# A change to a kernel

A Trainium2 kernel in Tile for eight cores. Each change is traced through the code before it is run; then its result is given, and at the end why.

## The inputs

From the reference program:

~~~python
kernel_name = 'mk_adj_resnorm_d2_adj_r2_1bdeec'
~~~

The reference program's inputs, by name, type and shape, before any split over the cores:

~~~text
x: bfloat16 [32, 256, 128]
adj: bfloat16 [32, 256, 256]
L0_gnn_w_se: bfloat16 [3, 128]
L0_gnn_b_se: bfloat16 [3]
L0_gnn_conv1_w: bfloat16 [128, 128, 1]
L0_gnn_bn1_g: bfloat16 [128]
L0_gnn_bn1_b: bfloat16 [128]
L0_gnn_bn1_m: bfloat16 [128]
L0_gnn_bn1_v: bfloat16 [128]
L0_gnn_conv2_w: bfloat16 [128, 128, 17]
L0_gnn_bn2_g: bfloat16 [128]
L0_gnn_bn2_b: bfloat16 [128]
L0_gnn_bn2_m: bfloat16 [128]
L0_gnn_bn2_v: bfloat16 [128]
L0_gnn_w_msg: bfloat16 [128, 128]
L0_gnn_b_msg: bfloat16 [128]
L0_gnn_w_ih: bfloat16 [384, 256]
L0_gnn_b_ih: bfloat16 [384]
L0_gnn_w_hh: bfloat16 [384, 128]
L0_gnn_b_hh: bfloat16 [384]
L1_gnn_eps: bfloat16 [1]
L1_gnn_W1: bfloat16 [128, 256]
L1_gnn_b1: bfloat16 [256]
L1_gnn_W2: bfloat16 [256, 128]
L1_gnn_b2: bfloat16 [128]
~~~

## The kernel

This version passes the check below.

~~~python
import numpy as np
import concourse.bass as bass
import concourse.tile as tile
from concourse import mybir
from concourse.libnrt import PhysicalAddress
from concourse.replica_groups import get_dma_mask_from_physical, logical_to_physical_core_id
BF = mybir.dt.bfloat16
F32 = mybir.dt.float32
AF = mybir.ActivationFunctionType
OP = mybir.AluOpType
EPS = 1e-5
NB = 4
P = 128
NT = 9
def input_shard_spec():
    eight = ("core_a", "core_b", "hbm")
    return {"x": (eight, None, None), "adj": (eight, None, None)}
def _dist_masks():
    m = np.zeros((P, 8), np.float32)
    for p in range(P):
        t = (p % 32) // 3
        if t == 0:
            m[p, 0], m[p, 4] = 1, 2
        elif t == 1:
            m[p, 1], m[p, 7] = 1, -1
        elif t == 2:
            m[p, 2], m[p, 7] = 1, -1
        elif t == 3:
            m[p, 3], m[p, 5] = 1, -1
        elif t == 4:
            m[p, 3], m[p, 6] = 1, -1
    return m
def kernel(tc: tile.TileContext, ins: dict, outs: list) -> None:
    nc = tc.nc
    pe, act, dve, pool, sp = nc.tensor, nc.scalar, nc.vector, nc.gpsimd, nc.sync
    out = outs[0][:]
    ins = {k: v[:] for k, v in ins.items()}
    with (
        tc.sbuf_pool(name="sb", bufs=1) as sb,
        tc.sbuf_pool(name="wk", bufs=2) as wk,
        tc.psum_pool(name="ps", bufs=8) as ps,
    ):
        def bank(dt=F32, cols=None):
            return ps.tile([P, cols or (512 if dt == F32 else 1024)], dt, name="bank", tag="bank")
        x_nat = sb.tile([P, NB, 2, P], BF, name="x_nat")
        adj_nat = sb.tile([P, NB, 2, 256], BF, name="adj_nat")
        c2_nat = sb.tile([P, P, 17], BF, name="c2_nat")
        c1_nat = sb.tile([P, P], BF, name="c1_nat")
        wmsg_nat = sb.tile([P, P], BF, name="wmsg_nat")
        wih_nat = sb.tile([P, 3, 256], BF, name="wih_nat")
        whh_nat = sb.tile([P, 3, P], BF, name="whh_nat")
        w1 = sb.tile([P, 256], BF, name="w1")
        w2 = sb.tile([P, 2, P], BF, name="w2")
        wse_nat = sb.tile([3, P], BF, name="wse_nat")
        vec_a = sb.tile([8, P], BF, name="vec_a")
        vec_b = sb.tile([8, P], BF, name="vec_b")
        bmsg = sb.tile([1, P], BF, name="bmsg")
        b2_bc = sb.tile([P, P], BF, name="b2_bc")
        eps_bc = sb.tile([P, 1], BF, name="eps_bc")
        masks = sb.tile([P, 8], F32, name="masks")
        masks_dram = nc.inline_tensor(_dist_masks(), name="dist_masks")
        xv = ins["x"].rearrange("b (p j) d -> p b j d", j=2)
        av = ins["adj"].rearrange("b (p j) m -> p b j m", j=2)
        sp.dma_start(out=x_nat[:, 0:2], in_=xv[:, 0:2])
        act.dma_start(out=c1_nat[:], in_=ins["L0_gnn_conv1_w"].rearrange("o i k -> o (i k)"))
        sp.dma_start(out=x_nat[:, 2:4], in_=xv[:, 2:4])
        act.dma_start(out=c2_nat[:], in_=ins["L0_gnn_conv2_w"])
        for i, n in enumerate(("bn1_g", "bn1_b", "bn1_m", "bn1_v", "bn2_g", "bn2_b", "bn2_m", "bn2_v")):
            (sp if i % 2 else pool).dma_start(out=vec_a[i : i + 1, :], in_=ins["L0_gnn_" + n].unsqueeze(0))
        sp.dma_start(out=wse_nat[:], in_=ins["L0_gnn_w_se"])
        sp.dma_start(out=wmsg_nat[:], in_=ins["L0_gnn_w_msg"])
        sp.dma_start(out=bmsg[:], in_=ins["L0_gnn_b_msg"].unsqueeze(0))
        sp.dma_start(out=masks[:], in_=masks_dram[:, :])
        sp.dma_start(out=adj_nat[:, 0:2], in_=av[:, 0:2])
        sp.dma_start(out=adj_nat[:, 2:4], in_=av[:, 2:4])
        sp.dma_start(out=wih_nat[:], in_=ins["L0_gnn_w_ih"].rearrange("(g p) c -> p g c", p=P))
        sp.dma_start(out=whh_nat[:], in_=ins["L0_gnn_w_hh"].rearrange("(g p) c -> p g c", p=P))
        pool.dma_start(out=vec_b[0:3, :], in_=ins["L0_gnn_b_ih"].rearrange("(g p) -> g p", p=P))
        pool.dma_start(out=vec_b[3:6, :], in_=ins["L0_gnn_b_hh"].rearrange("(g p) -> g p", p=P))
        pool.dma_start(out=vec_b[6:8, :], in_=ins["L1_gnn_b1"].rearrange("(g p) -> g p", p=P))
        pool.dma_start(out=eps_bc[:], in_=ins["L1_gnn_eps"].unsqueeze(0).partition_broadcast(P))
        sp.dma_start(out=w1[:], in_=ins["L1_gnn_W1"])
        sp.dma_start(out=w2[:], in_=ins["L1_gnn_W2"].rearrange("(k p) d -> p k d", p=P))
        pool.dma_start(out=b2_bc[:], in_=ins["L1_gnn_b2"].unsqueeze(0).partition_broadcast(P))
        ident_f = sb.tile([P, P], F32, name="ident_f")
        ident = sb.tile([P, P], BF, name="ident")
        ones = sb.tile([1, P], BF, name="ones")
        dve.memset(ident_f[:], 0.0)
        pool.affine_select(
            out=ident_f[:], in_=ident_f[:], compare_op=OP.not_equal, fill=1.0, base=0,
            pattern=[[-1, P]], channel_multiplier=1,
        )
        dve.tensor_copy(ident[:], ident_f[:])
        dve.memset(ones[:], 1.0)
        mhalf = sb.tile([P, 8], F32, name="mhalf")
        dve.memset(mhalf[:], -0.5)
        hpad = sb.tile([P, 3, NB, 136], BF, name="hpad")
        pool.memset(hpad[:], 0.0)
        wse_rep = sb.tile([P, 32], BF, name="wse_rep")
        pool.memset(wse_rep[:], 0.0)
        every = sb.tile([P, NB, 8, 256], BF, name="every")
        pool.memset(every[:], 0.0)
        xT = sb.tile([P, NB, 2, P], BF, name="xT")
        for h in range(2):
            t = bank(BF)
            for k in range(4):
                b, j = 2 * h + k // 2, k % 2
                pe.transpose(t[:, k * P : (k + 1) * P], x_nat[:, b, j, :], ident[:])
            act.copy(xT[:, 2 * h : 2 * h + 2].rearrange("p b j n -> p (b j n)"), t[:, 0:512])
        c1T = sb.tile([P, P], BF, name="c1T")
        wmsgT = sb.tile([P, P], BF, name="wmsgT")
        t = bank(BF)
        pe.transpose(t[:, 0:P], c1_nat[:], ident[:])
        pe.transpose(t[:, P : 2 * P], wmsg_nat[:], ident[:])
        pe.transpose(t[:, 2 * P : 2 * P + 3], wse_nat[:], ident[0:3, 0:3])
        dve.tensor_copy(c1T[:], t[:, 0:P])
        dve.tensor_copy(wmsgT[:], t[:, P : 2 * P])
        dve.tensor_copy(
            wse_rep[:, 0:15].rearrange("p (r c) -> p r c", c=3),
            t[:, 2 * P : 2 * P + 3].unsqueeze(1).to_broadcast([P, 5, 3]),
        )
        bn = sb.tile([P, 2, 4], F32, name="bn")
        t = bank(BF)
        pe.transpose(t[:, 0:8], vec_a[:], ident[0:8, 0:8])
        dve.tensor_copy(bn[:].rearrange("p a b -> p (a b)"), t[:, 0:8])
        bns = sb.tile([P, 2, 1], F32, name="bns")
        bnt = sb.tile([P, 2, 1], F32, name="bnt")
        dve.tensor_scalar(bns[:], bn[:, :, 3:4], EPS, None, op0=OP.add)
        pool.tensor_tensor(bns[:, :, 0], bns[:, :, 0], mhalf[:, 0:2], op=OP.pow)
        dve.tensor_tensor(bns[:], bns[:], bn[:, :, 0:1], op=OP.mult)
        dve.tensor_tensor(bnt[:], bn[:, :, 2:3], bns[:], op=OP.mult)
        dve.tensor_tensor(bnt[:], bn[:, :, 1:2], bnt[:], op=OP.subtract)
        for h in range(2):
            t = bank()
            pe.matmul(t[:], c1T[:], xT[:, 2 * h : 2 * h + 2].rearrange("p b j n -> p (b j n)"), start=True, stop=True)
            tv = t[:].rearrange("p (b j n) -> p j b n", b=2, j=2)
            act.activation(
                hpad[:, 0:2, 2 * h : 2 * h + 2, 4:132], tv, AF.Relu, bias=bnt[:, 0, :], scale=bns[:, 0, :]
            )
            pool.tensor_tensor(
                hpad[:, 2, 2 * h : 2 * h + 2, 4:132], hpad[:, 0, 2 * h : 2 * h + 2, 4:132],
                hpad[:, 1, 2 * h : 2 * h + 2, 4:132], op=OP.add,
            )
        s_ps = bank()
        for b in range(NB):
            pe.matmul(
                s_ps[32 * b : 32 * b + 32, 0:256], wse_rep[:], xT[:, b].rearrange("p j n -> p (j n)"),
                start=True, stop=True,
            )
        sh = sb.tile([P, 256], BF, name="sh")
        q = sb.tile([P, 256], F32, name="q")
        qhi = sb.tile([P, 256], BF, name="qhi")
        qlo = sb.tile([P, 256], BF, name="qlo")
        tl = sb.tile([P, 256], F32, name="tl")
        tr = sb.tile([P, 256], F32, name="tr")
        L = sb.tile([P, 256], BF, name="L")
        R = sb.tile([P, 256], BF, name="R")
        dve.tensor_copy(sh[:], s_ps[:, 0:256])
        dve.tensor_tensor(q[:], sh[:], sh[:], op=OP.mult)
        dve.tensor_copy(qhi[:], q[:])
        dve.tensor_tensor(qlo[:], q[:], qhi[:], op=OP.subtract)
        mk = lambda i: masks[:, i : i + 1]
        pool.tensor_scalar(tl[:], sh[:], mk(0), mk(3), op0=OP.mult, op1=OP.add)
        pool.tensor_scalar(tr[:], sh[:], mk(4), mk(7), op0=OP.mult, op1=OP.add)
        dve.scalar_tensor_tensor(tl[:], qhi[:], mk(1), tl[:], op0=OP.mult, op1=OP.add)
        dve.scalar_tensor_tensor(L[:], qlo[:], mk(2), tl[:], op0=OP.mult, op1=OP.add)
        dve.scalar_tensor_tensor(tr[:], qhi[:], mk(5), tr[:], op0=OP.mult, op1=OP.add)
        dve.scalar_tensor_tensor(R[:], qlo[:], mk(6), tr[:], op0=OP.mult, op1=OP.add)
        A = sb.tile([P, NB, 2, 256], BF, name="A")
        for b in range(NB):
            t = bank()
            rows = slice(32 * b, 32 * b + 32)
            for i in range(2):
                pe.matmul(
                    t[:, 256 * i : 256 * i + 256], L[rows, i * P : (i + 1) * P], R[rows, :], start=True, stop=True,
                    tile_position=(32 * b, 0),
                )
            act.activation(A[:, b].rearrange("p i n -> p (i n)"), t[:], AF.Exp)
        adjT = sb.tile([P, NB, 2, 256], BF, name="adjT")
        AM = sb.tile([P, NB, 2, 256], BF, name="AM")
        for h in range(2):
            t = bank(BF)
            for bb in range(2):
                b = 2 * h + bb
                for i in range(2):
                    for j in range(2):
                        pe.transpose(
                            t[:, bb * 512 + i * 256 + j * P :][:, 0:P],
                            adj_nat[:, b, j, :].rearrange("p (q i) -> p i q", i=2)[:, i, :], ident[:],
                        )
            dve.tensor_copy(adjT[:, 2 * h : 2 * h + 2].rearrange("p b i n -> p (b i n)"), t[:])
            for bb in range(2):
                b = 2 * h + bb
                dve.tensor_tensor(AM[:, b], A[:, b], adjT[:, b], op=OP.mult)
        diag = sb.tile([P, P], BF, name="diag")
        e1 = sb.tile([P, 1], F32, name="e1")
        dve.tensor_scalar(e1[:], eps_bc[:], 1.0, None, op0=OP.add)
        dve.tensor_scalar(diag[:], ident_f[:], e1[:], None, op0=OP.mult)
        for b in range(NB):
            for i in range(2):
                blk = adjT[:, b, i, i * P : (i + 1) * P]
                pool.tensor_tensor(blk, blk, diag[:], op=OP.add)
        msg = sb.tile([P, NB, 2, P], BF, name="msg")
        xnmp = sb.tile([P, NB, 256], BF, name="xnmp")
        for h in range(2):
            t = bank()
            pe.matmul(
                t[:], ones[:], bmsg[:].unsqueeze(1).to_broadcast([1, 4, P]), start=True, stop=False,
            )
            for k in range(4):
                b, i = 2 * h + k // 2, k % 2
                pe.matmul(t[:, k * P : (k + 1) * P], xT[:, b, i, :], wmsgT[:], start=False, stop=k == 3)
            act.activation(msg[:, 2 * h : 2 * h + 2].rearrange("p b i e -> p (b i e)"), t[:], AF.Relu)
        E = sb.tile([P, NT, P], BF, name="E")
        D0 = sb.tile([P, NT, P], BF, name="D0")
        D1 = sb.tile([P, NT, P], BF, name="D1")
        O = sb.tile([P, 8, P], BF, name="O")
        for taps, dst in (((0, 2, 4, 6), E[:, 0:4]), ((8, 10, 12, 14, 16), E[:, 4:9]),
                          ((1, 3, 5, 7), O[:, 0:4]), ((9, 11, 13, 15), O[:, 4:8])):
            t = bank(BF)
            for n, k in enumerate(taps):
                pe.transpose(t[:, n * P : (n + 1) * P], c2_nat[:, :, k], ident[:])
            act.copy(dst.rearrange("p k o -> p (k o)"), t[:, 0 : len(taps) * P])
        dve.tensor_tensor(D0[:, 0:8], O[:], E[:, 0:8], op=OP.subtract)
        dve.tensor_scalar(D0[:, 8:9], E[:, 8:9], -1.0, None, op0=OP.mult)
        dve.tensor_tensor(D1[:, 1:9], O[:], E[:, 1:9], op=OP.subtract)
        dve.tensor_scalar(D1[:, 0:1], E[:, 0:1], -1.0, None, op0=OP.mult)
        wihT = sb.tile([P, 2, 3, P], BF, name="wihT")
        whhT = sb.tile([P, 3, P], BF, name="whhT")
        t = bank(BF)
        for c in range(2):
            for g in range(3):
                pe.transpose(t[:, (c * 3 + g) * P :][:, 0:P], wih_nat[:, g, c * P : (c + 1) * P], ident[:])
        act.copy(wihT[:].rearrange("p c g o -> p (c g o)"), t[:, 0 : 6 * P])
        t = bank(BF)
        for g in range(3):
            pe.transpose(t[:, g * P : (g + 1) * P], whh_nat[:, g, :], ident[:])
        pe.transpose(t[:, 3 * P : 3 * P + 8], vec_b[:], ident[0:8, 0:8])
        dve.tensor_copy(whhT[:].rearrange("p g o -> p (g o)"), t[:, 0 : 3 * P])
        vb = sb.tile([P, 8], F32, name="vb")
        dve.tensor_copy(vb[:], t[:, 3 * P : 3 * P + 8])
        brz = sb.tile([P, 2], F32, name="brz")
        dve.tensor_tensor(brz[:], vb[:, 0:2], vb[:, 3:5], op=OP.add)
        dve.tensor_scalar(brz[:, 1:2], brz[:, 1:2], -1.0, None, op0=OP.mult)
        for h in range(2):
            t = bank()
            for bb in range(2):
                b = 2 * h + bb
                for i in range(2):
                    pe.matmul(
                        t[:, bb * 256 : bb * 256 + 256], msg[:, b, i, :], AM[:, b, i, :], start=i == 0, stop=i == 1
                    )
            dve.tensor_copy(xnmp[:, 2 * h : 2 * h + 2].rearrange("p b n -> p (b n)"), t[:])
        x2 = sb.tile([P, NB, 256], BF, name="x2")
        pool.tensor_scalar(x2[:], xT[:].rearrange("p b j n -> p b (j n)"), 2.0, 0.0, op0=OP.mult, op1=OP.add)
        outt = sb.tile([P, NB, 2, P], BF, name="outt")
        def layer_norm(srcs, dsts, nblk):
            st = wk.tile([P, nblk, 6], F32, name="st")
            mv = wk.tile([P, nblk, 2], F32, name="mv")
            rs = wk.tile([P, nblk], F32, name="rs")
            for k in range(nblk):
                dve.bn_stats(st[:, k, :], srcs(k))
                dve.bn_aggr(mv[:, k, :], st[:, k, :])
            dve.tensor_scalar(rs[:], mv[:, :, 1], EPS, None, op0=OP.add)
            pool.tensor_tensor(rs[:], rs[:], mhalf[:, 0:nblk], op=OP.pow)
            for k in range(nblk):
                dve.tensor_scalar(
                    dsts(k), srcs(k), mv[:, k, 0:1], rs[:, k : k + 1], op0=OP.subtract, op1=OP.mult
                )
        def gather(cc, every, outt, b):
            for arm in tc.SwitchCoreId([mybir.EngineType.Pool], n=128):
                r = arm.logical % 8
                first = arm.logical - r
                phys = [logical_to_physical_core_id(first + k) for k in range(8)]
                masks_in = [get_dma_mask_from_physical(p, phys[0]) for p in phys[1:]]
                root = PhysicalAddress.from_phys(phys[0])
                if r:
                    cc.remote_dma(
                        every[:, b, r, :], outt[:, b].rearrange("p j d -> p (j d)"), remote_sem=cc.sems[b],
                        pid=root.pnc, routing_id=root.rid, dma_engine_mask=masks_in[r - 1],
                    )
                else:
                    cc.wait_entry_barrier(synchronizes=[every[:, b]])
                    cc.wait_inc(cc.sems[b], sum(m.bit_count() for m in masks_in), acquire=[every[:, b]])
        with tc.collective(replica_groups=[list(range(8))], shared_outs=[every[:]], sems=NB) as cc:
            for h in range(2):
                bs = slice(2 * h, 2 * h + 2)
                flat = lambda a: a.rearrange("p b n -> p (b n)")
                m = bank()
                q0 = bank()
                for k in range(NT):
                    pe.matmul(m[:, 0:256], E[:, k, :], hpad[:, 2, bs, k : k + P], start=k == 0, stop=k == NT - 1)
                tm = wk.tile([P, 2, P], BF, name="tm")
                act.activation(
                    tm[:].rearrange("p b n -> p (b n)"), m[:, 0:256], AF.Identity, bias=bnt[:, 1, :], scale=bns[:, 1, :]
                )
                for j, D, src in ((0, D0, 1), (1, D1, 0)):
                    for k in range(NT):
                        pe.matmul(
                            q0[:, j * 256 : j * 256 + 256], D[:, k, :], hpad[:, src, bs, k : k + P],
                            start=k == 0, stop=k == NT - 1,
                        )
                u = wk.tile([P, 2, 2, P], BF, name="u")
                for b in range(2):
                    dve.tensor_tensor(
                        u[:, b], tm[:, b].unsqueeze(1).to_broadcast([P, 2, P]), xT[:, 2 * h + b], op=OP.add
                    )
                y = wk.tile([P, 2, 256], BF, name="y")
                qv = q0[:].rearrange("p (j b n) -> p b j n", j=2, b=2)
                for b in range(2):
                    dve.scalar_tensor_tensor(
                        y[:, b].rearrange("p (j n) -> p j n", j=2), qv[:, b], bns[:, 1, :], u[:, b],
                        op0=OP.mult, op1=OP.add,
                    )
                xc = wk.tile([P, 2, 256], BF, name="xc")
                dve.tensor_scalar(xc[:], y[:], 0.0, None, op0=OP.max)
                xTh = xT[:, bs].rearrange("p b j n -> p (b j n)")
                xnh = flat(xnmp[:, bs])
                xch = flat(xc[:])
                gh = bank()
                pe.matmul(gh[:], whhT[:, 2, :], xTh, start=True, stop=True)
                gr, gz, gn = bank(), bank(), bank()
                for g, t in ((0, gr), (1, gz)):
                    pe.matmul(t[:], whhT[:, g, :], xTh, start=True, stop=False)
                    pe.matmul(t[:], wihT[:, 1, g, :], xnh, start=False, stop=False)
                    pe.matmul(t[:], wihT[:, 0, g, :], xch, start=False, stop=True)
                pe.matmul(gn[:], wihT[:, 1, 2, :], xnh, start=True, stop=False)
                pe.matmul(gn[:], wihT[:, 0, 2, :], xch, start=False, stop=True)
                r = wk.tile([P, 512], BF, name="r")
                zc = wk.tile([P, 512], BF, name="zc")
                act.activation(r[:], gr[:], AF.Sigmoid, bias=brz[:, 0:1])
                act.activation(zc[:], gz[:], AF.Sigmoid, bias=brz[:, 1:2], scale=-1.0)
                un = wk.tile([P, 512], F32, name="un")
                dve.scalar_tensor_tensor(un[:], gh[:], vb[:, 5:6], r[:], op0=OP.add, op1=OP.mult)
                dve.tensor_tensor(un[:], gn[:], un[:], op=OP.add)
                nn = wk.tile([P, 512], BF, name="nn")
                act.activation(nn[:], un[:], AF.Tanh, bias=vb[:, 2:3])
                w = wk.tile([P, 512], BF, name="w")
                dve.tensor_tensor(w[:], xTh, nn[:], op=OP.subtract)
                dve.tensor_tensor(w[:], w[:], zc[:], op=OP.mult)
                v = wk.tile([P, 512], BF, name="v")
                dve.tensor_tensor(v[:], flat(x2[:, bs]), w[:], op=OP.subtract)
                t = bank(BF)
                for k in range(4):
                    pe.transpose(t[:, k * P : (k + 1) * P], v[:, k * P : (k + 1) * P], ident[:])
                x1 = wk.tile([P, 2, 2, P], BF, name="x1")
                layer_norm(
                    lambda k: t[:, k * P : (k + 1) * P], lambda k: x1[:, k // 2, k % 2, :], 4
                )
                x1b = wk.tile([P, 2, 2, P], F32, name="x1b")
                for k in range(4):
                    pool.tensor_tensor(x1b[:, k // 2, k % 2, :], x1[:, k // 2, k % 2, :], b2_bc[:], op=OP.add)
                ag = bank()
                for b in range(2):
                    for i in range(2):
                        pe.matmul(
                            ag[:, b * 256 : b * 256 + 256], x1[:, b, i, :], adjT[:, 2 * h + b, i, :],
                            start=i == 0, stop=i == 1,
                        )
                hT = wk.tile([P, 512], BF, name="hT")
                dve.tensor_copy(hT[:], ag[:])
                h1 = wk.tile([P, 2, 512], BF, name="h1")
                for k in range(2):
                    t1 = bank()
                    pe.matmul(t1[:], w1[:, k * P : (k + 1) * P], hT[:], start=True, stop=True)
                    if k == 0:
                        act.activation(h1[:, k, :], t1[:], AF.Relu, bias=vb[:, 6:7])
                    else:
                        dve.tensor_scalar(h1[:, k, :], t1[:], vb[:, 7:8], 0.0, op0=OP.add, op1=OP.max)
                o = bank()
                for n in range(4):
                    for k in range(2):
                        pe.matmul(
                            o[:, n * P : (n + 1) * P], h1[:, k, n * P : (n + 1) * P], w2[:, k, :],
                            start=k == 0, stop=k == 1,
                        )
                y2 = wk.tile([P, 4, P], F32, name="y2")
                dve.tensor_tensor(
                    y2[:].rearrange("p n d -> p (n d)"), o[:], x1b[:].rearrange("p b j d -> p (b j d)"), op=OP.add
                )
                layer_norm(lambda k: y2[:, k, :], lambda k: outt[:, 2 * h + k // 2, k % 2, :], 4)
                for b in (2 * h, 2 * h + 1):
                    gather(cc, every, outt, b)
            ov = out.rearrange("(r b) (p j) d -> b p r (j d)", b=NB, j=2)
            for b in range(NB):
                sp.dma_start(out=ov[b][:, 0, :], in_=outt[:, b].rearrange("p j d -> p (j d)"))
                sp.dma_start(out=ov[b][:, 1:8, :], in_=every[:, b, 1:8, :])
~~~

## The check

Each version is built for the chip and then run in the instruction-level simulator with its race detector on. The run must end, and the outputs must be finite and agree with the reference within bounds. A version can fail by a data race, a semaphore race, a deadlock, NaN or inf, wrong values, a read of memory that it has not written, or a refusal by the build. The simulator fills memory that was never written with NaN and refuses most reads of bytes that still belong to an earlier tile. Tile gives a tile its slot at its first write; tiles of one tag take their slots in the order in which the code first writes them, while other ready work may be reordered; a deadlock over slots is found when the kernel is built. The race detector takes semaphore waits and drains, with what follows from them, as order. Queue order serves between TensorE's matmuls and transposes, except in the row-tile case below; on another engine it does not order a compute instruction's write after an earlier compute instruction's read, whatever the distance. It also counts as data races, when nothing orders them, two engines on one PSUM bank and 32-partition quadrant, reads included; two matmuls from different row tiles of one tiling mode into one bank and quadrant; and two Pool instructions in which different Q7 cores both read or both write the same 16 partitions, the cores being counted from each operand's start partition. A wait on an engine's compute instruction covers its earlier compute instructions. Most reads of SBUF or PSUM bytes last written under another tensor's name are refused, padding included.

## Change 1, to the kernel above

~~~diff
--- before.py
+++ after.py
@@ -30,6 +30,8 @@
         elif t == 4:
             m[p, 3], m[p, 6] = 1, -1
     return m
+def _centering():
+    return (np.eye(P) - 1.0 / P).astype(np.float32)
 def kernel(tc: tile.TileContext, ins: dict, outs: list) -> None:
     nc = tc.nc
     pe, act, dve, pool, sp = nc.tensor, nc.scalar, nc.vector, nc.gpsimd, nc.sync
@@ -37,11 +39,34 @@
     ins = {k: v[:] for k, v in ins.items()}
     with (
         tc.sbuf_pool(name="sb", bufs=1) as sb,
-        tc.sbuf_pool(name="wk", bufs=2) as wk,
+        tc.sbuf_pool(name="wk", bufs=4) as wk,
         tc.psum_pool(name="ps", bufs=8) as ps,
     ):
-        def bank(dt=F32, cols=None):
-            return ps.tile([P, cols or (512 if dt == F32 else 1024)], dt, name="bank", tag="bank")
+        def bank(dt=F32):
+            return ps.tile([P, 512 if dt == F32 else 1024], dt, name="bank", tag="bank")
+        zeros = sb.tile([P, 512], BF, name="zeros")
+        dve.memset(zeros[:], 0.0)
+        ident_f = sb.tile([P, P], F32, name="ident_f")
+        ident = sb.tile([P, P], BF, name="ident")
+        pool.memset(ident_f[:], 0.0)
+        pool.affine_select(
+            out=ident_f[:], in_=ident_f[:], compare_op=OP.not_equal, fill=1.0, base=0,
+            pattern=[[-1, P]], channel_multiplier=1,
+        )
+        dve.tensor_copy(ident[:], ident_f[:])
+        cent2 = sb.tile([P, P], BF, name="cent2")
+        centm = sb.tile([P, P], BF, name="centm")
+        dve.tensor_scalar(cent2[:], ident_f[:], 2.0, -2.0 / P, op0=OP.mult, op1=OP.add)
+        dve.tensor_scalar(centm[:], ident_f[:], -1.0, 1.0 / P, op0=OP.mult, op1=OP.add)
+        ones = sb.tile([1, P], BF, name="ones")
+        dve.memset(ones[:], 1.0)
+        mhalf = sb.tile([P, 8], F32, name="mhalf")
+        dve.memset(mhalf[:], -0.5)
+        hpad = sb.tile([P, 3, NB, 136], BF, name="hpad")
+        dve.memset(hpad[:, :, :, 0:4], 0.0)
+        dve.memset(hpad[:, :, :, 132:136], 0.0)
+        wse_rep = sb.tile([P, 32], BF, name="wse_rep")
+        dve.memset(wse_rep[:], 0.0)
         x_nat = sb.tile([P, NB, 2, P], BF, name="x_nat")
         adj_nat = sb.tile([P, NB, 2, 256], BF, name="adj_nat")
         c2_nat = sb.tile([P, P, 17], BF, name="c2_nat")
@@ -52,25 +77,28 @@
         w1 = sb.tile([P, 256], BF, name="w1")
         w2 = sb.tile([P, 2, P], BF, name="w2")
         wse_nat = sb.tile([3, P], BF, name="wse_nat")
-        vec_a = sb.tile([8, P], BF, name="vec_a")
+        vec_a = [sb.tile([4, P], BF, name=f"vec_a{i}") for i in range(2)]
         vec_b = sb.tile([8, P], BF, name="vec_b")
         bmsg = sb.tile([1, P], BF, name="bmsg")
         b2_bc = sb.tile([P, P], BF, name="b2_bc")
         eps_bc = sb.tile([P, 1], BF, name="eps_bc")
         masks = sb.tile([P, 8], F32, name="masks")
         masks_dram = nc.inline_tensor(_dist_masks(), name="dist_masks")
+        every = sb.tile([P, NB, 8, 256], BF, name="every")
         xv = ins["x"].rearrange("b (p j) d -> p b j d", j=2)
         av = ins["adj"].rearrange("b (p j) m -> p b j m", j=2)
         sp.dma_start(out=x_nat[:, 0:2], in_=xv[:, 0:2])
-        act.dma_start(out=c1_nat[:], in_=ins["L0_gnn_conv1_w"].rearrange("o i k -> o (i k)"))
+        for i, n in enumerate(("v", "g", "m", "b")):
+            act.dma_start(out=vec_a[0][i : i + 1, :], in_=ins["L0_gnn_bn1_" + n].unsqueeze(0))
+        sp.dma_start(out=c1_nat[:], in_=ins["L0_gnn_conv1_w"].rearrange("o i k -> o (i k)"))
         sp.dma_start(out=x_nat[:, 2:4], in_=xv[:, 2:4])
-        act.dma_start(out=c2_nat[:], in_=ins["L0_gnn_conv2_w"])
-        for i, n in enumerate(("bn1_g", "bn1_b", "bn1_m", "bn1_v", "bn2_g", "bn2_b", "bn2_m", "bn2_v")):
-            (sp if i % 2 else pool).dma_start(out=vec_a[i : i + 1, :], in_=ins["L0_gnn_" + n].unsqueeze(0))
+        for i, n in enumerate(("v", "g", "m", "b")):
+            pool.dma_start(out=vec_a[1][i : i + 1, :], in_=ins["L0_gnn_bn2_" + n].unsqueeze(0))
         sp.dma_start(out=wse_nat[:], in_=ins["L0_gnn_w_se"])
+        sp.dma_start(out=c2_nat[:], in_=ins["L0_gnn_conv2_w"])
         sp.dma_start(out=wmsg_nat[:], in_=ins["L0_gnn_w_msg"])
+        sp.dma_start(out=masks[:], in_=masks_dram[:, :])
         sp.dma_start(out=bmsg[:], in_=ins["L0_gnn_b_msg"].unsqueeze(0))
-        sp.dma_start(out=masks[:], in_=masks_dram[:, :])
         sp.dma_start(out=adj_nat[:, 0:2], in_=av[:, 0:2])
         sp.dma_start(out=adj_nat[:, 2:4], in_=av[:, 2:4])
         sp.dma_start(out=wih_nat[:], in_=ins["L0_gnn_w_ih"].rearrange("(g p) c -> p g c", p=P))
@@ -82,71 +110,56 @@
         sp.dma_start(out=w1[:], in_=ins["L1_gnn_W1"])
         sp.dma_start(out=w2[:], in_=ins["L1_gnn_W2"].rearrange("(k p) d -> p k d", p=P))
         pool.dma_start(out=b2_bc[:], in_=ins["L1_gnn_b2"].unsqueeze(0).partition_broadcast(P))
-        ident_f = sb.tile([P, P], F32, name="ident_f")
-        ident = sb.tile([P, P], BF, name="ident")
-        ones = sb.tile([1, P], BF, name="ones")
-        dve.memset(ident_f[:], 0.0)
-        pool.affine_select(
-            out=ident_f[:], in_=ident_f[:], compare_op=OP.not_equal, fill=1.0, base=0,
-            pattern=[[-1, P]], channel_multiplier=1,
-        )
-        dve.tensor_copy(ident[:], ident_f[:])
-        dve.memset(ones[:], 1.0)
-        mhalf = sb.tile([P, 8], F32, name="mhalf")
-        dve.memset(mhalf[:], -0.5)
-        hpad = sb.tile([P, 3, NB, 136], BF, name="hpad")
-        pool.memset(hpad[:], 0.0)
-        wse_rep = sb.tile([P, 32], BF, name="wse_rep")
-        pool.memset(wse_rep[:], 0.0)
-        every = sb.tile([P, NB, 8, 256], BF, name="every")
-        pool.memset(every[:], 0.0)
+        t = bank()
+        for _ in range(7):
+            pe.matmul(t[:], zeros[:, 0:P], zeros[:], start=True, stop=True)
         xT = sb.tile([P, NB, 2, P], BF, name="xT")
+        xTb = xT[:].rearrange("p b j n -> p b (j n)")
         for h in range(2):
             t = bank(BF)
             for k in range(4):
                 b, j = 2 * h + k // 2, k % 2
                 pe.transpose(t[:, k * P : (k + 1) * P], x_nat[:, b, j, :], ident[:])
             act.copy(xT[:, 2 * h : 2 * h + 2].rearrange("p b j n -> p (b j n)"), t[:, 0:512])
+        bns, bnt = [], []
+        def batch_norm(i):
+            c = sb.tile([P, 4], F32, name=f"bn{i}")
+            s_ = sb.tile([P, 1], F32, name=f"bns{i}")
+            t_ = sb.tile([P, 1], F32, name=f"bnt{i}")
+            t = bank(BF)
+            pe.transpose(t[:, 0:4], vec_a[i][:], ident[0:4, 0:4])
+            dve.tensor_scalar(s_[:], t[:, 0:1], EPS, None, op0=OP.add)
+            pool.tensor_tensor(s_[:], s_[:], mhalf[:, 0:1], op=OP.pow)
+            dve.tensor_copy(c[:], t[:, 0:4])
+            dve.tensor_tensor(s_[:], s_[:], c[:, 1:2], op=OP.mult)
+            dve.tensor_tensor(t_[:], c[:, 2:3], s_[:], op=OP.mult)
+            dve.tensor_tensor(t_[:], c[:, 3:4], t_[:], op=OP.subtract)
+            bns.append(s_)
+            bnt.append(t_)
+        batch_norm(0)
         c1T = sb.tile([P, P], BF, name="c1T")
-        wmsgT = sb.tile([P, P], BF, name="wmsgT")
         t = bank(BF)
         pe.transpose(t[:, 0:P], c1_nat[:], ident[:])
-        pe.transpose(t[:, P : 2 * P], wmsg_nat[:], ident[:])
-        pe.transpose(t[:, 2 * P : 2 * P + 3], wse_nat[:], ident[0:3, 0:3])
         dve.tensor_copy(c1T[:], t[:, 0:P])
-        dve.tensor_copy(wmsgT[:], t[:, P : 2 * P])
-        dve.tensor_copy(
-            wse_rep[:, 0:15].rearrange("p (r c) -> p r c", c=3),
-            t[:, 2 * P : 2 * P + 3].unsqueeze(1).to_broadcast([P, 5, 3]),
-        )
-        bn = sb.tile([P, 2, 4], F32, name="bn")
-        t = bank(BF)
-        pe.transpose(t[:, 0:8], vec_a[:], ident[0:8, 0:8])
-        dve.tensor_copy(bn[:].rearrange("p a b -> p (a b)"), t[:, 0:8])
-        bns = sb.tile([P, 2, 1], F32, name="bns")
-        bnt = sb.tile([P, 2, 1], F32, name="bnt")
-        dve.tensor_scalar(bns[:], bn[:, :, 3:4], EPS, None, op0=OP.add)
-        pool.tensor_tensor(bns[:, :, 0], bns[:, :, 0], mhalf[:, 0:2], op=OP.pow)
-        dve.tensor_tensor(bns[:], bns[:], bn[:, :, 0:1], op=OP.mult)
-        dve.tensor_tensor(bnt[:], bn[:, :, 2:3], bns[:], op=OP.mult)
-        dve.tensor_tensor(bnt[:], bn[:, :, 1:2], bnt[:], op=OP.subtract)
         for h in range(2):
             t = bank()
             pe.matmul(t[:], c1T[:], xT[:, 2 * h : 2 * h + 2].rearrange("p b j n -> p (b j n)"), start=True, stop=True)
             tv = t[:].rearrange("p (b j n) -> p j b n", b=2, j=2)
             act.activation(
-                hpad[:, 0:2, 2 * h : 2 * h + 2, 4:132], tv, AF.Relu, bias=bnt[:, 0, :], scale=bns[:, 0, :]
+                hpad[:, 0:2, 2 * h : 2 * h + 2, 4:132], tv, AF.Relu, bias=bnt[0][:], scale=bns[0][:]
             )
-            pool.tensor_tensor(
+            dve.tensor_tensor(
                 hpad[:, 2, 2 * h : 2 * h + 2, 4:132], hpad[:, 0, 2 * h : 2 * h + 2, 4:132],
                 hpad[:, 1, 2 * h : 2 * h + 2, 4:132], op=OP.add,
             )
+        t = bank(BF)
+        pe.transpose(t[:, 0:3], wse_nat[:], ident[0:3, 0:3])
+        dve.tensor_copy(
+            wse_rep[:, 0:15].rearrange("p (r c) -> p r c", c=3), t[:, 0:3].unsqueeze(1).to_broadcast([P, 5, 3])
+        )
         s_ps = bank()
         for b in range(NB):
-            pe.matmul(
-                s_ps[32 * b : 32 * b + 32, 0:256], wse_rep[:], xT[:, b].rearrange("p j n -> p (j n)"),
-                start=True, stop=True,
-            )
+            pe.matmul(s_ps[32 * b : 32 * b + 32, 0:256], wse_rep[:], xTb[:, b], start=True, stop=True)
         sh = sb.tile([P, 256], BF, name="sh")
         q = sb.tile([P, 256], F32, name="q")
         qhi = sb.tile([P, 256], BF, name="qhi")
@@ -155,17 +168,36 @@
         tr = sb.tile([P, 256], F32, name="tr")
         L = sb.tile([P, 256], BF, name="L")
         R = sb.tile([P, 256], BF, name="R")
+        mk = lambda i: masks[:, i : i + 1]
         dve.tensor_copy(sh[:], s_ps[:, 0:256])
+        pool.tensor_scalar(tl[:], sh[:], mk(0), mk(3), op0=OP.mult, op1=OP.add)
+        pool.tensor_scalar(tr[:], sh[:], mk(4), mk(7), op0=OP.mult, op1=OP.add)
         dve.tensor_tensor(q[:], sh[:], sh[:], op=OP.mult)
         dve.tensor_copy(qhi[:], q[:])
         dve.tensor_tensor(qlo[:], q[:], qhi[:], op=OP.subtract)
-        mk = lambda i: masks[:, i : i + 1]
-        pool.tensor_scalar(tl[:], sh[:], mk(0), mk(3), op0=OP.mult, op1=OP.add)
-        pool.tensor_scalar(tr[:], sh[:], mk(4), mk(7), op0=OP.mult, op1=OP.add)
         dve.scalar_tensor_tensor(tl[:], qhi[:], mk(1), tl[:], op0=OP.mult, op1=OP.add)
+        dve.scalar_tensor_tensor(tr[:], qhi[:], mk(5), tr[:], op0=OP.mult, op1=OP.add)
         dve.scalar_tensor_tensor(L[:], qlo[:], mk(2), tl[:], op0=OP.mult, op1=OP.add)
-        dve.scalar_tensor_tensor(tr[:], qhi[:], mk(5), tr[:], op0=OP.mult, op1=OP.add)
         dve.scalar_tensor_tensor(R[:], qlo[:], mk(6), tr[:], op0=OP.mult, op1=OP.add)
+        batch_norm(1)
+        c2_s = sb.tile([P, P, 17], BF, name="c2_s")
+        dve.tensor_scalar(
+            c2_s[:].rearrange("p i k -> p (i k)"), c2_nat[:].rearrange("p i k -> p (i k)"), bns[1][:], None, op0=OP.mult
+        )
+        E = sb.tile([P, NT, P], BF, name="E")
+        D0 = sb.tile([P, NT, P], BF, name="D0")
+        D1 = sb.tile([P, NT, P], BF, name="D1")
+        O = sb.tile([P, 8, P], BF, name="O")
+        for taps, dst in (((0, 2, 4, 6), E[:, 0:4]), ((8, 10, 12, 14, 16), E[:, 4:9]),
+                          ((1, 3, 5, 7), O[:, 0:4]), ((9, 11, 13, 15), O[:, 4:8])):
+            t = bank(BF)
+            for n, k in enumerate(taps):
+                pe.transpose(t[:, n * P : (n + 1) * P], c2_s[:, :, k], ident[:])
+            act.copy(dst.rearrange("p k o -> p (k o)"), t[:, 0 : len(taps) * P])
+        dve.tensor_tensor(D0[:, 0:8], O[:], E[:, 0:8], op=OP.subtract)
+        dve.tensor_scalar(D0[:, 8:9], E[:, 8:9], -1.0, None, op0=OP.mult)
+        dve.tensor_tensor(D1[:, 1:9], O[:], E[:, 1:9], op=OP.subtract)
+        dve.tensor_scalar(D1[:, 0:1], E[:, 0:1], -1.0, None, op0=OP.mult)
         A = sb.tile([P, NB, 2, 256], BF, name="A")
         for b in range(NB):
             t = bank()
@@ -200,6 +232,10 @@
             for i in range(2):
                 blk = adjT[:, b, i, i * P : (i + 1) * P]
                 pool.tensor_tensor(blk, blk, diag[:], op=OP.add)
+        wmsgT = sb.tile([P, P], BF, name="wmsgT")
+        t = bank(BF)
+        pe.transpose(t[:, 0:P], wmsg_nat[:], ident[:])
+        dve.tensor_copy(wmsgT[:], t[:, 0:P])
         msg = sb.tile([P, NB, 2, P], BF, name="msg")
         xnmp = sb.tile([P, NB, 256], BF, name="xnmp")
         for h in range(2):
@@ -211,20 +247,15 @@
                 b, i = 2 * h + k // 2, k % 2
                 pe.matmul(t[:, k * P : (k + 1) * P], xT[:, b, i, :], wmsgT[:], start=False, stop=k == 3)
             act.activation(msg[:, 2 * h : 2 * h + 2].rearrange("p b i e -> p (b i e)"), t[:], AF.Relu)
-        E = sb.tile([P, NT, P], BF, name="E")
-        D0 = sb.tile([P, NT, P], BF, name="D0")
-        D1 = sb.tile([P, NT, P], BF, name="D1")
-        O = sb.tile([P, 8, P], BF, name="O")
-        for taps, dst in (((0, 2, 4, 6), E[:, 0:4]), ((8, 10, 12, 14, 16), E[:, 4:9]),
-                          ((1, 3, 5, 7), O[:, 0:4]), ((9, 11, 13, 15), O[:, 4:8])):
-            t = bank(BF)
-            for n, k in enumerate(taps):
-                pe.transpose(t[:, n * P : (n + 1) * P], c2_nat[:, :, k], ident[:])
-            act.copy(dst.rearrange("p k o -> p (k o)"), t[:, 0 : len(taps) * P])
-        dve.tensor_tensor(D0[:, 0:8], O[:], E[:, 0:8], op=OP.subtract)
-        dve.tensor_scalar(D0[:, 8:9], E[:, 8:9], -1.0, None, op0=OP.mult)
-        dve.tensor_tensor(D1[:, 1:9], O[:], E[:, 1:9], op=OP.subtract)
-        dve.tensor_scalar(D1[:, 0:1], E[:, 0:1], -1.0, None, op0=OP.mult)
+        for h in range(2):
+            t = bank()
+            for bb in range(2):
+                b = 2 * h + bb
+                for i in range(2):
+                    pe.matmul(
+                        t[:, bb * 256 : bb * 256 + 256], msg[:, b, i, :], AM[:, b, i, :], start=i == 0, stop=i == 1
+                    )
+            act.copy(xnmp[:, 2 * h : 2 * h + 2].rearrange("p b n -> p (b n)"), t[:])
         wihT = sb.tile([P, 2, 3, P], BF, name="wihT")
         whhT = sb.tile([P, 3, P], BF, name="whhT")
         t = bank(BF)
@@ -242,32 +273,115 @@
         brz = sb.tile([P, 2], F32, name="brz")
         dve.tensor_tensor(brz[:], vb[:, 0:2], vb[:, 3:5], op=OP.add)
         dve.tensor_scalar(brz[:, 1:2], brz[:, 1:2], -1.0, None, op0=OP.mult)
-        for h in range(2):
-            t = bank()
-            for bb in range(2):
-                b = 2 * h + bb
-                for i in range(2):
+        outt = sb.tile([P, NB, 2, P], BF, name="outt")
+        xc = sb.tile([P, NB, 256], BF, name="xc")
+        def conv2(h):
+            bs = slice(2 * h, 2 * h + 2)
+            m, q0 = bank(), bank()
+            for k in range(NT):
+                pe.matmul(m[:, 0:256], E[:, k, :], hpad[:, 2, bs, k : k + P], start=k == 0, stop=k == NT - 1)
+            tm = wk.tile([P, 2, P], BF, name="tm")
+            act.copy(tm[:].rearrange("p b n -> p (b n)"), m[:, 0:256])
+            u = wk.tile([P, 2, 2, P], BF, name="u")
+            for b in range(2):
+                pool.tensor_tensor(
+                    u[:, b], tm[:, b].unsqueeze(1).to_broadcast([P, 2, P]), xT[:, 2 * h + b], op=OP.add
+                )
+            first = True
+            for j, D, src in ((0, D0, 1), (1, D1, 0)):
+                for k in range(NT):
                     pe.matmul(
-                        t[:, bb * 256 : bb * 256 + 256], msg[:, b, i, :], AM[:, b, i, :], start=i == 0, stop=i == 1
+                        q0[:, j * 256 : j * 256 + 256], D[:, k, :], hpad[:, src, bs, k : k + P],
+                        start=first, stop=False,
                     )
-            dve.tensor_copy(xnmp[:, 2 * h : 2 * h + 2].rearrange("p b n -> p (b n)"), t[:])
-        x2 = sb.tile([P, NB, 256], BF, name="x2")
-        pool.tensor_scalar(x2[:], xT[:].rearrange("p b j n -> p b (j n)"), 2.0, 0.0, op0=OP.mult, op1=OP.add)
-        outt = sb.tile([P, NB, 2, P], BF, name="outt")
-        def layer_norm(srcs, dsts, nblk):
+                    first = False
+            for j in range(2):
+                pe.matmul(q0[:, j * 256 : j * 256 + 256], ident[:], u[:, :, j, :], start=False, stop=j == 1)
+            act.activation(
+                xc[:, bs].rearrange("p b (j n) -> p j b n", j=2), q0[:].rearrange("p (j b n) -> p j b n", j=2, b=2),
+                AF.Relu, bias=bnt[1][:],
+            )
+        def gates(b):
+            rg, zn = bank(), bank()
+            r_, g_, z_, n_ = rg[:, 0:256], rg[:, 256:512], zn[:, 0:256], zn[:, 256:512]
+            x_, p_, c_ = xTb[:, b], xnmp[:, b], xc[:, b]
+            pe.matmul(r_, whhT[:, 0, :], x_, start=True, stop=False)
+            pe.matmul(g_, whhT[:, 2, :], x_, start=False, stop=False)
+            pe.matmul(z_, whhT[:, 1, :], x_, start=True, stop=False)
+            pe.matmul(r_, wihT[:, 1, 0, :], p_, start=False, stop=False)
+            pe.matmul(z_, wihT[:, 1, 1, :], p_, start=False, stop=False)
+            pe.matmul(n_, wihT[:, 1, 2, :], p_, start=False, stop=False)
+            pe.matmul(r_, wihT[:, 0, 0, :], c_, start=False, stop=True)
+            pe.matmul(z_, wihT[:, 0, 1, :], c_, start=False, stop=False)
+            pe.matmul(n_, wihT[:, 0, 2, :], c_, start=False, stop=True)
+            r = wk.tile([P, 256], BF, name="r")
+            zc = wk.tile([P, 256], BF, name="zc")
+            act.activation(r[:], r_, AF.Sigmoid, bias=brz[:, 0:1])
+            act.activation(zc[:], z_, AF.Sigmoid, bias=brz[:, 1:2], scale=-1.0)
+            un = wk.tile([P, 256], BF, name="un")
+            dve.scalar_tensor_tensor(un[:], g_, vb[:, 5:6], r[:], op0=OP.add, op1=OP.mult)
+            pe.matmul(n_, ident[:], un[:], start=False, stop=True, skip_group_check=True)
+            nn = wk.tile([P, 256], BF, name="nn")
+            act.activation(nn[:], n_, AF.Tanh, bias=vb[:, 2:3])
+            w = wk.tile([P, 256], BF, name="w")
+            dve.tensor_tensor(w[:], x_, nn[:], op=OP.subtract)
+            pz = wk.tile([P, 256], BF, name="pz")
+            dve.tensor_tensor(pz[:], w[:], zc[:], op=OP.mult)
+            return pz
+        def stats(src, nblk):
             st = wk.tile([P, nblk, 6], F32, name="st")
             mv = wk.tile([P, nblk, 2], F32, name="mv")
             rs = wk.tile([P, nblk], F32, name="rs")
             for k in range(nblk):
-                dve.bn_stats(st[:, k, :], srcs(k))
+                dve.bn_stats(st[:, k, :], src(k))
+            for k in range(nblk):
                 dve.bn_aggr(mv[:, k, :], st[:, k, :])
             dve.tensor_scalar(rs[:], mv[:, :, 1], EPS, None, op0=OP.add)
             pool.tensor_tensor(rs[:], rs[:], mhalf[:, 0:nblk], op=OP.pow)
-            for k in range(nblk):
+            return mv, rs
+        def second_layer(b, pz):
+            c = bank()
+            for j in range(2):
+                cs = slice(j * P, (j + 1) * P)
+                pe.matmul(c[:, cs], xT[:, b, j, :], cent2[:], start=j == 0, stop=False)
+                pe.matmul(c[:, cs], pz[:, cs], centm[:], start=False, stop=j == 1)
+            _, rs = stats(lambda k: c[:, k * P : (k + 1) * P], 2)
+            x1 = wk.tile([P, 2, P], BF, name="x1")
+            dve.tensor_tensor(
+                x1[:], c[:, 0:256].rearrange("p (j d) -> p j d", j=2), rs[:].unsqueeze(2).to_broadcast([P, 2, P]),
+                op=OP.mult,
+            )
+            x1b = wk.tile([P, 2, P], BF, name="x1b")
+            pool.tensor_tensor(x1b[:], x1[:], b2_bc[:].unsqueeze(1).to_broadcast([P, 2, P]), op=OP.add)
+            ag = bank()
+            for i in range(2):
+                pe.matmul(ag[:, 0:256], x1[:, i, :], adjT[:, b, i, :], start=i == 0, stop=i == 1)
+            hT = wk.tile([P, 256], BF, name="hT")
+            act.copy(hT[:], ag[:, 0:256])
+            h1 = wk.tile([P, 2, 256], BF, name="h1")
+            for k in range(2):
+                t1 = bank()
+                pe.matmul(t1[:, 0:256], w1[:, k * P : (k + 1) * P], hT[:], start=True, stop=True)
+                if k == 0:
+                    act.activation(h1[:, k, :], t1[:, 0:256], AF.Relu, bias=vb[:, 6:7])
+                else:
+                    dve.tensor_scalar(h1[:, k, :], t1[:, 0:256], vb[:, 7:8], 0.0, op0=OP.add, op1=OP.max)
+            o = bank()
+            pe.matmul(o[:, 0:256], ident[:], x1b[:].rearrange("p j d -> p (j d)"), start=True, stop=False)
+            for k in range(2):
+                for j in range(2):
+                    pe.matmul(
+                        o[:, j * P : (j + 1) * P], h1[:, k, j * P : (j + 1) * P], w2[:, k, :],
+                        start=False, stop=k == 1 and j == 1,
+                    )
+            mv, rs = stats(lambda k: o[:, k * P : (k + 1) * P], 2)
+            for j in range(2):
                 dve.tensor_scalar(
-                    dsts(k), srcs(k), mv[:, k, 0:1], rs[:, k : k + 1], op0=OP.subtract, op1=OP.mult
+                    outt[:, b, j, :], o[:, j * P : (j + 1) * P], mv[:, j, 0:1], rs[:, j : j + 1],
+                    op0=OP.subtract, op1=OP.mult,
                 )
-        def gather(cc, every, outt, b):
+        ov = out.rearrange("(r b) (p j) d -> b p r (j d)", b=NB, j=2)
+        def gather(cc, b):
             for arm in tc.SwitchCoreId([mybir.EngineType.Pool], n=128):
                 r = arm.logical % 8
                 first = arm.logical - r
@@ -282,106 +396,20 @@
                 else:
                     cc.wait_entry_barrier(synchronizes=[every[:, b]])
                     cc.wait_inc(cc.sems[b], sum(m.bit_count() for m in masks_in), acquire=[every[:, b]])
+            sp.dma_start(out=ov[b][:, 0, :], in_=outt[:, b].rearrange("p j d -> p (j d)"))
+            sp.dma_start(out=ov[b][:, 1:8, :], in_=every[:, b, 1:8, :])
         with tc.collective(replica_groups=[list(range(8))], shared_outs=[every[:]], sems=NB) as cc:
-            for h in range(2):
-                bs = slice(2 * h, 2 * h + 2)
-                flat = lambda a: a.rearrange("p b n -> p (b n)")
-                m = bank()
-                q0 = bank()
-                for k in range(NT):
-                    pe.matmul(m[:, 0:256], E[:, k, :], hpad[:, 2, bs, k : k + P], start=k == 0, stop=k == NT - 1)
-                tm = wk.tile([P, 2, P], BF, name="tm")
-                act.activation(
-                    tm[:].rearrange("p b n -> p (b n)"), m[:, 0:256], AF.Identity, bias=bnt[:, 1, :], scale=bns[:, 1, :]
-                )
-                for j, D, src in ((0, D0, 1), (1, D1, 0)):
-                    for k in range(NT):
-                        pe.matmul(
-                            q0[:, j * 256 : j * 256 + 256], D[:, k, :], hpad[:, src, bs, k : k + P],
-                            start=k == 0, stop=k == NT - 1,
-                        )
-                u = wk.tile([P, 2, 2, P], BF, name="u")
-                for b in range(2):
-                    dve.tensor_tensor(
-                        u[:, b], tm[:, b].unsqueeze(1).to_broadcast([P, 2, P]), xT[:, 2 * h + b], op=OP.add
-                    )
-                y = wk.tile([P, 2, 256], BF, name="y")
-                qv = q0[:].rearrange("p (j b n) -> p b j n", j=2, b=2)
-                for b in range(2):
-                    dve.scalar_tensor_tensor(
-                        y[:, b].rearrange("p (j n) -> p j n", j=2), qv[:, b], bns[:, 1, :], u[:, b],
-                        op0=OP.mult, op1=OP.add,
-                    )
-                xc = wk.tile([P, 2, 256], BF, name="xc")
-                dve.tensor_scalar(xc[:], y[:], 0.0, None, op0=OP.max)
-                xTh = xT[:, bs].rearrange("p b j n -> p (b j n)")
-                xnh = flat(xnmp[:, bs])
-                xch = flat(xc[:])
-                gh = bank()
-                pe.matmul(gh[:], whhT[:, 2, :], xTh, start=True, stop=True)
-                gr, gz, gn = bank(), bank(), bank()
-                for g, t in ((0, gr), (1, gz)):
-                    pe.matmul(t[:], whhT[:, g, :], xTh, start=True, stop=False)
-                    pe.matmul(t[:], wihT[:, 1, g, :], xnh, start=False, stop=False)
-                    pe.matmul(t[:], wihT[:, 0, g, :], xch, start=False, stop=True)
-                pe.matmul(gn[:], wihT[:, 1, 2, :], xnh, start=True, stop=False)
-                pe.matmul(gn[:], wihT[:, 0, 2, :], xch, start=False, stop=True)
-                r = wk.tile([P, 512], BF, name="r")
-                zc = wk.tile([P, 512], BF, name="zc")
-                act.activation(r[:], gr[:], AF.Sigmoid, bias=brz[:, 0:1])
-                act.activation(zc[:], gz[:], AF.Sigmoid, bias=brz[:, 1:2], scale=-1.0)
-                un = wk.tile([P, 512], F32, name="un")
-                dve.scalar_tensor_tensor(un[:], gh[:], vb[:, 5:6], r[:], op0=OP.add, op1=OP.mult)
-                dve.tensor_tensor(un[:], gn[:], un[:], op=OP.add)
-                nn = wk.tile([P, 512], BF, name="nn")
-                act.activation(nn[:], un[:], AF.Tanh, bias=vb[:, 2:3])
-                w = wk.tile([P, 512], BF, name="w")
-                dve.tensor_tensor(w[:], xTh, nn[:], op=OP.subtract)
-                dve.tensor_tensor(w[:], w[:], zc[:], op=OP.mult)
-                v = wk.tile([P, 512], BF, name="v")
-                dve.tensor_tensor(v[:], flat(x2[:, bs]), w[:], op=OP.subtract)
-                t = bank(BF)
-                for k in range(4):
-                    pe.transpose(t[:, k * P : (k + 1) * P], v[:, k * P : (k + 1) * P], ident[:])
-                x1 = wk.tile([P, 2, 2, P], BF, name="x1")
-                layer_norm(
-                    lambda k: t[:, k * P : (k + 1) * P], lambda k: x1[:, k // 2, k % 2, :], 4
-                )
-                x1b = wk.tile([P, 2, 2, P], F32, name="x1b")
-                for k in range(4):
-                    pool.tensor_tensor(x1b[:, k // 2, k % 2, :], x1[:, k // 2, k % 2, :], b2_bc[:], op=OP.add)
-                ag = bank()
-                for b in range(2):
-                    for i in range(2):
-                        pe.matmul(
-                            ag[:, b * 256 : b * 256 + 256], x1[:, b, i, :], adjT[:, 2 * h + b, i, :],
-                            start=i == 0, stop=i == 1,
-                        )
-                hT = wk.tile([P, 512], BF, name="hT")
-                dve.tensor_copy(hT[:], ag[:])
-                h1 = wk.tile([P, 2, 512], BF, name="h1")
-                for k in range(2):
-                    t1 = bank()
-                    pe.matmul(t1[:], w1[:, k * P : (k + 1) * P], hT[:], start=True, stop=True)
-                    if k == 0:
-                        act.activation(h1[:, k, :], t1[:], AF.Relu, bias=vb[:, 6:7])
-                    else:
-                        dve.tensor_scalar(h1[:, k, :], t1[:], vb[:, 7:8], 0.0, op0=OP.add, op1=OP.max)
-                o = bank()
-                for n in range(4):
-                    for k in range(2):
-                        pe.matmul(
-                            o[:, n * P : (n + 1) * P], h1[:, k, n * P : (n + 1) * P], w2[:, k, :],
-                            start=k == 0, stop=k == 1,
-                        )
-                y2 = wk.tile([P, 4, P], F32, name="y2")
-                dve.tensor_tensor(
-                    y2[:].rearrange("p n d -> p (n d)"), o[:], x1b[:].rearrange("p b j d -> p (b j d)"), op=OP.add
-                )
-                layer_norm(lambda k: y2[:, k, :], lambda k: outt[:, 2 * h + k // 2, k % 2, :], 4)
-                for b in (2 * h, 2 * h + 1):
-                    gather(cc, every, outt, b)
-            ov = out.rearrange("(r b) (p j) d -> b p r (j d)", b=NB, j=2)
-            for b in range(NB):
-                sp.dma_start(out=ov[b][:, 0, :], in_=outt[:, b].rearrange("p j d -> p (j d)"))
-                sp.dma_start(out=ov[b][:, 1:8, :], in_=every[:, b, 1:8, :])
+            conv2(0)
+            p0 = gates(0)
+            p1 = gates(1)
+            second_layer(0, p0)
+            conv2(1)
+            p2 = gates(2)
+            second_layer(1, p1)
+            p3 = gates(3)
+            gather(cc, 0)
+            second_layer(2, p2)
+            gather(cc, 1)
+            second_layer(3, p3)
+            gather(cc, 2)
+            gather(cc, 3)
~~~

### Trace

1. The hunks, in order.
- `_centering()` is added; nothing calls it.
- `wk` goes from two to four buffers, and `bank` loses `cols`.
- Constants move to the top. `zeros`, `cent2` and `centm` are new; `hpad` is cleared at its edges only.
- `vec_a` becomes two `[4, P]` tiles, and the DMA queues are reshuffled. `every` is declared among the loads, and `pool.memset(every[:], 0.0)` goes.
- Seven warm-up matmuls, `batch_norm(i)`, a separate `wse` transpose and a reordered distance block are added.
- `c2_s` scales the conv2 weights, and the tap transposes move up.
- `wmsgT` and `xnmp` move; `x2` goes.
- The loop over `h` becomes `conv2`, `gates`, `stats` and `second_layer`; `gather` also issues the output DMAs.

2. Does `hpad` keep unwritten columns? The memsets write 0:4 and 132:136 in all three planes. Planes 0 and 1 get 4:132 from the activation, and plane 2 gets it from `dve.tensor_tensor`. Tap k reads `k : k + P`: k=0 reads 0:128, k=4 reads 4:132 and k=8 reads 8:136. Every byte has a writer.

3. Are the batch-norm columns right? The rows are loaded as v, g, m, b. `s_` is (column 0 + EPS)^-0.5 times column 1; `t_` is column 3 minus column 2 times `s_`. Pool touches only `s_` and `mhalf`, both in SBUF. `c2_nat` holds the output channel on the partition, so `bns[1][:]` scales each output channel. The activation for `xc` then adds only `bnt[1][:]`, and the algebra matches the old `m*s + t + x + q0*s`.

4. `conv2`, bank `q0`: does the second half accumulate on stale data? The j=0, k=0 matmul has `start=True`, and the Trainium skill's PSUM page says that this clears the bits of the whole 2 KiB bank. Taps 1 to 8 add in columns 0:256. The j=1, k=0 matmul has `start=False` and finds clear bits in 256:512, so it overwrites; the next eight add. Then `ident` times `u[:, :, j, :]` adds with layout (b n), the layout of `q0`. The only stop is the last matmul, on the same bank. The arithmetic closes.

5. `gates`: `r_` starts its bank, and `g_` follows without start into clear bits. `z_` starts the other bank, and `n_` follows in the same way. Each group ends with `stop=True`. The later line `pe.matmul(n_, ident[:], un[:], start=False, stop=True, skip_group_check=True)` finds its bits set, so it adds `un`. ScalarE reads `z_` in that bank before this matmul in code order; Tile serializes same-bank accesses of two engines. There is no bank conflict.

6. `second_layer`: `cent2` has diagonal 2 - 2/128 = 1.984375 and off-diagonal -1/64; `centm` has -127/128 and 1/128. All four are exact in bfloat16. `c` is therefore the centered 2x - w·zc, and multiplication by `rs` completes the norm. `c` starts once at j=0; j=1 overwrites where the bits are clear. `o` starts over all 256 columns with `x1b` through the identity, and four matmuls add. VectorE takes one PSUM tensor input in the multiplication by `rs`; the final `tensor_scalar` has one tensor and two fp32 pointer scalars. `un` and `x1b` become bfloat16, a small rounding.

7. Slots: can eight banks or four `wk` buffers form a cycle? `conv2` holds two banks, each `gates` two, and `second_layer` uses `c`, `ag`, two `t1` and `o`, each read soon after. Every dependency points backward in code order, and first writes follow that order. `pz` has at most two or three live among four. The warm-up bank has no reader, so nothing holds it after its matmuls. No cycle appears. The SBUF growth is `c2_s` at 4,352 bytes per partition plus small `wk` tiles, far from the limit.

8. Pool order: `gather(cc, 0)` blocks Pool on the root until the other cores send batch 0. Those cores need nothing of the root's later work, and the old code also had Pool arithmetic after its first gathers. Semaphore `cc.sems[b]` is still one per batch, and the wait total is unchanged.

9. Who writes `every` now? The removed line wrote all 4 x 8 x 256 elements on every core. The remaining writer is `cc.remote_dma(every[:, b, r, :], ...)`, which names the root through `pid=root.pnc, routing_id=root.rid`. The root, r=0, receives slots 1 to 7, and its wait acquires `every[:, b]`. On the root the read of `every[:, b, 1:8, :]` is covered, and slot 0 is not read.

10. On core r=3, the arm sends `outt` into the root's slot 3 and waits for nothing into its own `every`. No instruction writes any byte of that core's local `every`. Is the output DMA limited to the root? `sp.dma_start(out=ov[b][:, 1:8, :], in_=every[:, b, 1:8, :])` stands outside the `for arm` loop, so all eight cores execute it. On the seven non-root cores it reads 7 x 256 elements per partition that were never written, four times. In the starting kernel those bytes were zero, from the memset.

11. Could `shared_outs=[every[:]]` fill the bytes? The printed lines show only a declaration and a remote destination; no line stores data locally. Whether the comparison uses the non-root outputs is not printed. Their old zeros suggest that they are not compared for value, which leaves some room for a pass. The read itself remains: the simulator fills these bytes with NaN, and reading unwritten memory is a listed failure.

12. The arithmetic, PSUM groups, slots and semaphores close. The one fault found is certain on every schedule for cores 1 to 7: the output DMA reads a local `every` whose only initializing write was removed. It is met first at batch 0, as soon as `gather(cc, 0)` issues that DMA. The forecast is a read of never-written memory, with NaN in an output as the nearby alternative. The uncertainty lies in how non-root outputs are treated.

Verdict before the run: it reads memory that it has not written, or goes out of bounds (chance of passing: 38 in 100).

### Result

The version read memory that it had not written, or went out of bounds.

~~~text
concourse.bass_interp.WorkerFailure: Worker process crashed during simulation: 2 (exit code 1), 3 (exit code 1)
Worker 2 raised RuntimeError: Attempt to read data for sbuf tensor every_142 (id: 32) accessed memory that's uninitialized
(The other workers' errors are in this exception's `raised`, and on stderr.)
~~~

## Trying a fix

Steps 9 to 12 found this fault. Workers 2 and 3 crashed, and worker 2's message names `every_142` (id 32), the local `every` that senders read through `every[:, b, 1:8, :]`. Restoring `pool.memset(every[:], 0.0)` writes those bytes on every core and keeps the early output DMAs.

~~~diff
--- before.py
+++ after.py
@@ -111,4 +111,5 @@
         sp.dma_start(out=w2[:], in_=ins["L1_gnn_W2"].rearrange("(k p) d -> p k d", p=P))
         pool.dma_start(out=b2_bc[:], in_=ins["L1_gnn_b2"].unsqueeze(0).partition_broadcast(P))
+        pool.memset(every[:], 0.0)
         t = bank()
         for _ in range(7):
~~~

The memset covers all 4 x 8 x 256 elements per partition, so the seven senders read zeros as before the change. On the root it precedes the entry barrier that synchronizes `every[:, b]`, as in the starting kernel. It takes no extra SBUF. The remaining risk is a fault the crash hid: the shared-bank groups in `gates`, the bfloat16 rounding, or output DMAs issued between gathers. Chance of passing: 82 in 100.

The patched version passed the check.

The patched version passed, which confirms that clearing `every` on each core removes the unwritten read; it was not run on a chip. The patch cures the fault and adds no wait beyond the memset's own dependencies. It gives up one part of the change, the removal of the 4 x 8 x 256 element clear on Pool. As only `every[:, b, 1:8, :]` is read back, clearing slots 1 to 7 would do by the code; no run tested that.

## Why change 1 failed

The deciding rule comes from the check: most reads of memory that the version has not written, this DMA's among them, are refused, whatever becomes of the data. A remote write fills only the buffer of the core it is addressed to, here the root, so the same read is covered there and uncovered on the other seven cores. Before the change, the memset ran on every core ahead of the collective. On a chip the DMA would copy leftover bytes into non-root outputs; whether those are used is not printed, so harm is unclear (not run).

The trace in hindsight. The forecast was right, by the right cause: steps 9 and 10 decided it.

Step 5 is false in "Each group ends with `stop=True`": the only matmul into `g_` and the last into `z_` carry `stop=False`; `r_` and `n_` end with True.

Step 7 is false about SBUF growth: by the declared shapes the `wk` tiles fall from 2 × 19,088 to 4 × 7,240 bytes per partition, and the new `zeros`, `cent2` and `centm` are left out of its count.

Step 8 is false in "blocks Pool on the root until the other cores send batch 0": by default `cc.wait_inc` executes nothing and holds no engine; later accesses to `every[:, b]` wait.

Step 11's doubt about non-root outputs is settled for this check: the read itself is refused before any comparison. The patched version then passed with those bytes zeroed.

To carry over. When a change removes the clearing of a buffer that other cores fill on one root only, check whether any core other than the root still reads its own copy, as a read outside the per-core arms does on all of them.
